# A change to a kernel

A Trainium2 kernel in Tile for eight cores. Each change is traced through the code before it is run; then its result is given, and at the end why.

## The inputs

From the reference program:

~~~python
kernel_name = 'mk_prb_d1_jaxref_r4_a6d52a'
~~~

The reference program's inputs, by name, type and shape, before any split over the cores:

~~~text
L0_attn_x: bfloat16 [1, 4096, 256]
L0_attn_Wq: bfloat16 [256, 256]
L0_attn_bq: bfloat16 [256]
L0_attn_Wk: bfloat16 [256, 256]
L0_attn_bk: bfloat16 [256]
L0_attn_Wv: bfloat16 [256, 256]
L0_attn_bv: bfloat16 [256]
L0_attn_Wo: bfloat16 [256, 256]
L0_attn_bo: bfloat16 [256]
L0_attn_gamma: bfloat16 [256]
L0_attn_beta: bfloat16 [256]
L0_attn_W1: bfloat16 [256, 1024]
L0_attn_b1: bfloat16 [1024]
L0_attn_W2: bfloat16 [1024, 256]
L0_attn_b2: bfloat16 [256]
L0_ffn_gate_w: bfloat16 [8, 256]
L0_ffn_gate_b: bfloat16 [8]
L0_ffn_up_w: bfloat16 [8, 816, 256]
L0_ffn_up_b: bfloat16 [8, 816]
L0_ffn_gp_w: bfloat16 [8, 816, 256]
L0_ffn_gp_b: bfloat16 [8, 816]
L0_ffn_down_w: bfloat16 [8, 256, 816]
L0_ffn_down_b: bfloat16 [8, 256]
~~~

## The kernel

This version passes the check below. Parts that the changes do not touch are left out, as marked.

~~~python
from concourse.replica_groups import get_cc_xor_peer_info
import concourse.bass as bass
from concourse import mybir
from concourse.dve_ops import TENSOR_MUL_SAT, TENSOR_TENSOR_REDUCE_ADD_MIN
FP = mybir.dt.float32
BF = mybir.dt.bfloat16
I32 = mybir.dt.int32
I16 = mybir.dt.int16
U32 = mybir.dt.uint32
ACT = mybir.ActivationFunctionType
ALU = mybir.AluOpType
AX = mybir.AxisListType
ENG = mybir.EngineType
NEG = -1e30
BIG = 3.0e38
DIRECT = 6
def input_shard_spec():
    return {}
def kernel(tc, ins, outs):
    nc = tc.nc
    x = ins["L0_attn_x"][0]
    out = outs[0][0]
    D, T, E, F, FF = 256, 512, 8, 816, 1024
    scale = 32.0 ** -0.5
    why = "the core index is in range(8)"
    with tc.sbuf_pool(name="const", bufs=1) as cp, \
         tc.sbuf_pool(name="work", bufs=2) as wp, \
         tc.psum_pool(name="psS", bufs=2) as psS, \
         tc.psum_pool(name="psA", bufs=2) as psA, \
         tc.psum_pool(name="psM", bufs=4) as psM:
        def ps(pool=psM):
            return pool.tile([128, 512], FP, name="mm", tag="mm")
        def psb(pool=psM):
            return pool.tile([128, 1024], BF, name="mmb", tag="mm")
        ident = cp.tile([128, 128], BF, name="ident")
        nc.gpsimd.memset(ident[:], 0.0)
        nc.gpsimd.affine_select(out=ident[:], in_=ident[:], compare_op=ALU.not_equal, fill=1.0,
                                base=0, pattern=[[-1, 128]], channel_multiplier=1)
        mhalf = cp.tile([128, 8], FP, name="mhalf")
        nc.gpsimd.memset(mhalf[:], -0.5)
        pid_s = nc.sync.partition_id()
        own = cp.tile([128, 4, D], BF, name="x_own")
        halo = cp.tile([128, D], BF, name="x_halo")
        lstart = nc.s_assert_within(pid_s * T - (pid_s > 0) * 64, 0, 4032, skip_runtime_bounds_check_because=why)
        rstart = nc.s_assert_within(pid_s * T + T - (pid_s > 6) * 64, 0, 4032, skip_runtime_bounds_check_because=why)
        nc.sync.dma_start(out=own[:], in_=x[bass.ds(pid_s * T, T), :].rearrange("(t p) d -> p t d", p=128))
        nc.sync.dma_start(out=halo[0:64, :], in_=x[bass.ds(lstart, 64), :])
        nc.sync.dma_start(out=halo[64:128, :], in_=x[bass.ds(rstart, 64), :])
        W = {}
        def load_w(n):
            W[n] = cp.tile([128, 2, D], BF, name=n)
            nc.sync.dma_start(out=W[n][:], in_=ins["L0_attn_" + n][:, :].rearrange("(k p) n -> p k n", p=128))
        for n in ("Wk", "Wq", "Wv"):
            load_w(n)
        w1 = cp.tile([128, 2, FF], BF, name="w1")
        w2 = cp.tile([128, 8, D], BF, name="w2")
        two = "(a b) -> a b"
        RQ, RK, RV, RGW, NA = 0, 2, 4, 6, 22
        rowa = cp.tile([NA, 128], BF, name="rowa")
        for at, n, src in ((RGW, 16, ins["L0_ffn_gate_w"][:, :].rearrange("e (k b) -> (e k) b", b=128)),
                           (RK, 2, ins["L0_attn_bk"][:].rearrange(two, b=128)),
                           (RQ, 2, ins["L0_attn_bq"][:].rearrange(two, b=128)),
                           (RV, 2, ins["L0_attn_bv"][:].rearrange(two, b=128))):
            nc.scalar.dma_start(out=rowa[at:at + n, :], in_=src)
        gbb = cp.tile([128, 1, E], BF, name="gbb")
        nc.scalar.dma_start(out=gbb[:, 0, :], in_=ins["L0_ffn_gate_b"][None, :].broadcast_to([128, E]))
        gT, uT, dT = [], [], []
        dL = cp.tile([128, E, D], BF, name="dL")
        for e in range(E):
            g = cp.tile([128, 2, F], BF, name=f"gT{e}")
            u = cp.tile([128, 2, F], BF, name=f"uT{e}")
            d = cp.tile([128, 6, D], BF, name=f"dT{e}")
            nc.sync.dma_start_transpose(out=g[:], in_=ins["L0_ffn_gp_w"][e])
            nc.sync.dma_start_transpose(out=u[:], in_=ins["L0_ffn_up_w"][e])
            if e == 0:
                load_w("Wo")
                nc.sync.dma_start_transpose(out=dL[:].rearrange("p e d -> p (e d)").rearrange("p (o n) -> p o n", o=1),
                                            in_=ins["L0_ffn_down_w"][:, :, 688:816].rearrange("e d f -> (e d) f"))
            nc.sync.dma_start_transpose(out=d[:], in_=ins["L0_ffn_down_w"][e][:, 0:768])
            gT.append(g); uT.append(u); dT.append(d)
            if e == 1:
                nc.sync.dma_start(out=w1[:], in_=ins["L0_attn_W1"][:, :].rearrange("(k p) n -> p k n", p=128))
                nc.sync.dma_start(out=w2[:], in_=ins["L0_attn_W2"][:, :].rearrange("(k p) n -> p k n", p=128))
        wq, wk, wv, wo = W["Wq"], W["Wk"], W["Wv"], W["Wo"]
        def down_w(e, m, k):
            return dT[e][:, m, k * 128:(k + 1) * 128] if m < 6 else dL[:, e, k * 128:(k + 1) * 128]
        ones = cp.tile([128, 128], BF, name="ones")
        nc.vector.memset(ones[:], 1.0)
        zero = cp.tile([128, 128], BF, name="zero")
        nc.vector.memset(zero[:], 0.0)
        tri = cp.tile([128, 128], BF, name="tri")
        nc.vector.memset(tri[:], 1.0)
        masks = cp.tile([128, 3, 256], BF, name="masks")
        nc.vector.memset(masks[:], 0.0)
        tab = cp.tile([128, 9, 64], BF, name="tab")
# ... lines 96 to 186 stand in the diff
                for k in range(2):
                    nc.tensor.matmul(p[:, m * 128:(m + 1) * 128], wk[:, k, m * 128:(m + 1) * 128], xnT[:, k, 512:640],
                                     start=k == 0, stop=k == 1)
            for m in range(2):
                nc.scalar.activation(kT[:, m, 512:640], p[:, m * 128:(m + 1) * 128], ACT.Identity, bias=cola[:, RK + m:RK + m + 1])
        def values(j):
            p = ps(psA)
            for k in range(2):
                nc.tensor.matmul(p[:, 0:D], xnT[:, k, j * 128:(j + 1) * 128], wv[:, k, :], start=k == 0, stop=k == 1)
# ... lines 196 to 245 stand in the diff
        nc.vector.memset(ubr[:], 0.0)
        gpb = ins["L0_ffn_gp_b"]
        nc.gpsimd.dma_start(out=ubr[0:E, :], in_=ins["L0_ffn_up_b"][:, :])
        for at, n, src in ((RGP, 48, gpb[:, 0:768].rearrange("e (m b) -> e m b", b=128)),
                           (RGP + 48, 8, gpb[:, 688:816]),
                           (RD, 16, ins["L0_ffn_down_b"][:, :].rearrange("e (k b) -> (e k) b", b=128)),
                           (R1, 8, ins["L0_attn_b1"][:].rearrange(two, b=128)),
                           (RG, 2, ins["L0_attn_gamma"][:].rearrange(two, b=128)),
                           (RB, 2, ins["L0_attn_beta"][:].rearrange(two, b=128))):
            nc.gpsimd.dma_start(out=rowb[at:at + n, :], in_=src)
        bc = cp.tile([128, 4, D], BF, name="bc")
        for i, n in ((3, "bo"), (1, "beta"), (2, "b2"), (0, "gamma")):
            nc.gpsimd.dma_start(out=bc[:, i, :], in_=ins["L0_attn_" + n][None, :].broadcast_to([128, D]))
        yT = []
        for e in range(2):
            yT.append(cp.tile([128, 2, 512], BF, name=f"yT{e}"))
# ... lines 262 to 270 stand in the diff
            nc.vector.memset(dL[0:80, :, :], 0.0)
        hints = "an expert gets at most one slot per token"
        offs = {}
        def extents(e):
            offs[e] = nc.values_load(cnt[0:1, 1, e:e + 1], engines=[ENG.DVE if e >= DIRECT else ENG.Pool], min_val=0, max_val=1024,
                                     skip_runtime_bounds_check_because=hints)
            for eng, et in ((nc.tensor, ENG.PE), (nc.scalar, ENG.Activation), (nc.vector, ENG.DVE)):
                n = nc.values_load(cnt[0:1, 0, e:e + 1], engines=[et], min_val=1, max_val=512,
                                   skip_runtime_bounds_check_because=hints)
                eng.move_shape([eng.shape_register(e)], [[(1, n)]])
                if et == ENG.PE:
                    eng.move_shape([eng.shape_register(8 + e)], [[(0, n)]])
                if et == ENG.Activation:
                    eng.move_shape([eng.shape_register(8 + e), eng.shape_register(16 + e)], [[(1, n), (512, 4)], [(1, n), (512, 3)]])
        def pe(ap, e):
            return ap.shape_from_register(nc.tensor.shape_register(e))
        def ac(ap, e):
            return ap.shape_from_register(nc.scalar.shape_register(e))
        def dv(ap, e):
            return ap.shape_from_register(nc.vector.shape_register(e))
        xres = cp.tile([128, 4, D], FP, name="xres")
        bow = cp.tile([128, 1, D], FP, name="bow")
        bowr = cp.tile([128, D], BF, name="bowr")
        nc.vector.memset(bowr[:], 0.0)
        pair = cp.tile([128, 128], BF, name="pair")
        nc.vector.memset(pair[:], 0.0)
        nc.vector.memset(pair[0:1, :], 1.0)
        nc.vector.memset(pair[32:33, :], 1.0)
        def residuals():
            p = ps(psA)
            for k in range(2):
                nc.tensor.matmul(p[:, 0:D], colab[:, RV + k:RV + k + 1].broadcast_to([128, 128]), wo[:, k, :], start=k == 0, stop=k == 1)
            nc.vector.tensor_tensor(out=bow[0:64, 0, :], in0=p[0:64, 0:D], in1=bc[0:64, 3, :], op=ALU.add)
            nc.vector.tensor_copy(bowr[0:1, :], bow[0:1, 0, :])
            nc.vector.tensor_copy(bowr[32:33, :], bow[32:33, 0, :])
            nc.vector.tensor_tensor(out=bowr[32:33, :], in0=bow[32:33, 0, :], in1=bowr[32:33, :], op=ALU.subtract)
            nc.gpsimd.tensor_tensor(out=bc[:, 2, :], in0=bc[:, 2, :], in1=bc[:, 1, :], op=ALU.add)
            for t in range(4):
                nc.gpsimd.tensor_tensor(out=xres[:, t, :], in0=own[:, t, :], in1=bc[:, 2, :], op=ALU.add)
        z = cp.tile([128, 4, D], BF, name="z")
        P, PT, oo, last = {}, {}, {}, {}
        def scores(t, g):
            mi = 0 if t == 0 else (2 if t == 3 else 1)
            if g == 0:
# ... lines 315 to 329 stand in the diff
                p = psb(psA)
                for h in range(8):
                    nc.tensor.transpose(p[:, h * 128:(h + 1) * 128], P[t][:, h, kt * 128:(kt + 1) * 128], ident[:])
                (nc.vector.tensor_copy if kt == 0 else nc.scalar.copy)(PT[t][:, kt, :, :], p[:].rearrange("p (h q) -> p h q", h=8))
        def pv(t):
            O = ps(psA)
            for h in range(8):
                for kt in range(2):
                    nc.tensor.matmul(O[:, h * 33:(h + 1) * 33], PT[t][:, kt, h, :], v[:, t + kt, h, :],
                                     start=kt == 0, stop=kt == 1)
            Ov = O[:, 0:264].rearrange("p (h d) -> p h d", h=8)
            rc = wp.tile([128, 8, 1], FP, name="rc")
            nc.vector.reciprocal(rc[:], Ov[:, :, 32:33])
            oo[t] = wp.tile([128, 8, 32], BF, name="o")
            nc.vector.tensor_tensor(out=oo[t][:], in0=Ov[:, :, 0:32], in1=rc[:].broadcast_to([128, 8, 32]), op=ALU.mult)
        oT = {}
        def turn(t):
            oT[t] = wp.tile([128, 2, 128], BF, name="oT")
            p = psb(psA)
            of = oo[t][:].rearrange("p h d -> p (h d)")
            for k in range(2):
                nc.tensor.transpose(p[:, k * 128:(k + 1) * 128], of[:, k * 128:(k + 1) * 128], ident[:])
            nc.vector.tensor_copy(oT[t][:], p[:, 0:256].rearrange("p (k q) -> p k q", k=2))
        def proj(t):
            p = ps(psA)
            nc.tensor.matmul(p[:, 0:D], ident[:], xn[:, t, :], start=True, stop=False)
            nc.tensor.matmul(p[:, 0:D], pair[:], bowr[:], start=False, stop=False)
            for k in range(2):
                nc.tensor.matmul(p[:, 0:D], oT[t][:, k, :], wo[:, k, :], start=False, stop=k == 1)
            held[t] = (p,) + ln_stats(lambda i: p[:, 0:D], 1, "2")
        held = {}
        def norm(t):
            p, mv2, rs2 = held.pop(t)
            nc.vector.tensor_scalar(z[:, t, :], p[:, 0:D], mv2[:, 0, 0:1], rs2[:, 0:1], ALU.subtract, ALU.mult)
            x1 = wp.tile([128, D], FP, name="x1", bufs=1)
            nc.gpsimd.tensor_tensor(out=x1[:], in0=z[:, t, :], in1=bc[:, 0, :], op=ALU.mult)
            nc.gpsimd.tensor_tensor(out=xres[:, t, :], in0=x1[:], in1=xres[:, t, :], op=ALU.add)
        x1T = cp.tile([128, 2, 512], BF, name="x1T", tag="xT")
        hT = cp.tile([128, 8, 512], BF, name="hT")
        def ffn_in(k):
            p = psb(psA)
            for t in range(4):
                nc.tensor.transpose(p[:, t * 128:(t + 1) * 128], z[:, t, k * 128:(k + 1) * 128], ident[:])
            nc.vector.tensor_scalar(x1T[:, k, :], p[:, 0:512], col(RG + k), col(RB + k), ALU.mult, ALU.add)
        def ffn_up(m, on_act=0):
            p = psS.tile([128, 512], FP, name="S")
            for k in range(2):
                nc.tensor.matmul(p[:], w1[:, k, m * 128:(m + 1) * 128], x1T[:, k, :], start=k == 0, stop=k == 1)
            if on_act:
                nc.scalar.activation(hT[:, m, :], p[:], ACT.Identity, bias=col(R1 + m))
            else:
                nc.vector.tensor_scalar(hT[:, m, :], p[:], col(R1 + m), None, ALU.add)
        def gelu(t):
            q = slice(t * 128, t * 128 + 128)
            with tc.issue_after(last["silu"]):
                last["gelu"] = nc.scalar.activation(hT[:, :, q], hT[:, :, q], ACT.Gelu).ins
        Yp = cp.tile([128, 2, 1536], BF, name="Yp")
        xg, hh = {}, {}
        Pe = {}
        def pick(e):
            extents(e)
            Pe[e] = wp.tile([128, 4, 512], BF, name="Pe")
            for t in range(4):
                nc.vector.tensor_scalar(dv(Pe[e][:, t, :], e), dv(iota[:, 0:512], e), posl[:, t, e:e + 1], None, ALU.is_equal)
        def gather(e):
            xg[e] = wp.tile([128, 2, 512], BF, name="xg")
            for k in range(2):
                p = ps()
                for t in range(4):
                    nc.tensor.matmul(pe(p[:], e), xn[:, t, k * 128:(k + 1) * 128], pe(Pe[e][:, t, :], e), start=t == 0, stop=t == 3)
                nc.scalar.activation(ac(xg[e][:, k, :], e), ac(p[:], e), ACT.Copy)
            hh[e] = wp.tile([128, 7, 512], BF, name="hh", bufs=3)
        gs = {}
        def gate(e, m):
            c0 = m * 128 if m < 6 else 688
            pg = ps()
            for k in range(2):
                nc.tensor.matmul(pe(pg[:], e), gT[e][:, k, c0:c0 + 128], pe(xg[e][:, k, :], e), start=k == 0, stop=k == 1)
            gs[e, m] = wp.tile([128, 512], BF, name="gs", bufs=3)
            nc.scalar.activation(ac(gs[e, m][:], e), ac(pg[:], e), ACT.Identity,
                                 bias=col(RGP + (e * 6 + m if m < 6 else 48 + e)))
        def glu(e, m):
# ... lines 412 to 416 left out
            pu = ps()
            nc.tensor.matmul(pe(pu[:], e), ubr[:, c0:c0 + 128],
                             ident[:, e:e + 1].broadcast_to([128, 512]).shape_from_register(nc.tensor.shape_register(8 + e)),
# ... lines 420 to 423 left out
        def silu(e, b=2):
            for h in range(2):
                if b in (h, 2):
                    q = hh[e][:, 0:4, :] if h == 0 else hh[e][:, 4:7, :]
                    with tc.issue_after(last["gelu"] if "gelu" in last else last["exp"]):
                        last["silu"] = nc.scalar.activation(ac(q, 8 * (h + 1) + e), ac(q, 8 * (h + 1) + e), ACT.Silu).ins
        def down(e):
            for k in range(2):
                p = ps()
                for m in range(7):
                    nc.tensor.matmul(pe(p[:], e), down_w(e, m, k), pe(hh[e][:, m, :], e), start=m == 0, stop=m == 6)
                if k == 0 or e == 7:
                    nc.vector.tensor_scalar(dv(yT[e][:, k, :], e), dv(p[:], e), col(RD + 2 * e + k), None, ALU.add)
                else:
                    nc.scalar.activation(ac(yT[e][:, k, :], e), ac(p[:], e), ACT.Identity, bias=col(RD + 2 * e + k))
            if e < DIRECT:
                nc.gpsimd.tensor_copy(Yp[:, :, bass.ds(offs[e], 512)], yT[e][:])
        def pack(e):
            nc.vector.tensor_copy(Yp[:, :, bass.ds(offs[e], 512)], yT[e][:])
        meta = cp.tile([128, 2, 4, 3], BF, name="meta")
        gp = cp.tile([128, 2, 4], FP, name="gp")
        ms = cp.tile([128, 8, 4], FP, name="ms")
        C = []
        ex = cp.tile([128, 4, E], FP, name="ex")
        def soft():
            nc.vector.tensor_tensor(out=ex[:], in0=top[:], in1=top[:, :, 0:1].broadcast_to([128, 4, E]), op=ALU.subtract)
            nc.scalar.activation(ex[:], ex[:], ACT.Exp)
        def weights():
            Z = cp.tile([128, 4], FP, name="Z")
            nc.vector.tensor_reduce(out=Z[:], in_=ex[:], axis=AX.X, op=ALU.add)
            nc.vector.scalar_tensor_tensor(Z[:], Z[:], 1e-20, ex[:, :, 0], ALU.mult, ALU.add)
            nc.vector.tensor_tensor(out=Z[:], in0=Z[:], in1=ex[:, :, 1], op=ALU.add)
            nc.vector.reciprocal(Z[:], Z[:])
            for t in range(4):
                nc.vector.memset(meta[:, :, t, 0:1], 128.0 * t)
            for r in range(2):
                nc.vector.tensor_copy(meta[:, r, :, 1], iotap[:].broadcast_to([128, 4]))
                nc.vector.tensor_tensor(out=meta[:, r, :, 2], in0=ex[:, :, r], in1=Z[:], op=ALU.mult)
            for r in range(2):
                nc.vector.tensor_tensor(out=M[:, r], in0=M[:, r], in1=pos[:], op=ALU.mult)
                nc.vector.tensor_reduce(out=gp[:, r], in_=M[:, r], axis=AX.X, op=ALU.add)
            nc.vector.tensor_scalar(gp[:], gp[:], -1.0, None, ALU.add)
        pm = {}
        P2 = {}
        def mark(i):
            P2[i] = wp.tile([128, 1024], BF, name="P2", bufs=1)
            nc.vector.tensor_scalar(P2[i][:], iota[:], gp[:, i // 4, i % 4:i % 4 + 1], None, ALU.is_equal)
        def slots(i):
            if i == 0:
                pm[0] = ps(psA)
                nc.tensor.matmul(pm[0][:, 0:32], zero[:], ident[:, 0:32], start=True, stop=False, skip_group_check=True)
            for c in range(8):
                nc.tensor.matmul(pm[0][:, c * 4:c * 4 + 3], P2[i][:, c * 128:(c + 1) * 128], meta[:, i // 4, i % 4, :],
                                 start=False, stop=i == 7, skip_group_check=True)
            if i == 7:
                nc.vector.tensor_copy(ms[:, :, 0:3], pm[0][:, 0:32].rearrange("p (c f) -> p c f", c=8)[:, :, 0:3])
                nc.vector.tensor_tensor(out=ms[:, :, 3], in0=ms[:, :, 0], in1=ms[:, :, 1], op=ALU.add)
        def spread(c):
            if c % 4 == 0:
                C.append(wp.tile([128, 4, 512], BF, name="C", tag="P"))
            nc.vector.tensor_scalar(C[c // 4][:, c % 4, :], iota[:, 0:512], ms[:, c, 3:4], ms[:, c, 2:3], ALU.is_equal, ALU.mult)
        yn = []
        po = {}
        fin = cp.tile([128, 4, D], BF, name="fin", tag="kT")
        def rows(h):
            yn.append(cp.tile([128, 4, D], BF, name=f"yn{h}", tag=("qT", "z")[h]))
            p = psb()
            for c in range(4):
                for k in range(2):
                    nc.tensor.transpose(p[:, (c * 2 + k) * 128:(c * 2 + k + 1) * 128],
                                        Yp[:, k, (h * 4 + c) * 128:(h * 4 + c + 1) * 128], ident[:])
            nc.vector.tensor_copy(yn[h][:], p[:].rearrange("p (c d) -> p c d", c=4))
        def third(t, pairs):
            n = len(pairs)
            if t not in po:
                po[t], parts[t] = ps(psA) if t < 2 else psS.tile([128, 512], FP, name="S"), 0
            first = parts[t] == 0
            parts[t] += 1
            for k, (a, b) in enumerate(pairs):
                nc.tensor.matmul(po[t][:, 0:D], a, b, start=first and k == 0, stop=parts[t] == 3 and k == n - 1)
            if parts[t] == 3:
                nc.vector.tensor_tensor(out=fin[:, t, :], in0=po[t][:, 0:D], in1=xres[:, t, :], op=ALU.add)
        parts = {}
        def combine(t, h):
            third(t, [(C[h][:, c, t * 128:(t + 1) * 128], yn[h][:, c, :]) for c in range(4)])
        def ffn_down(t):
            third(t, [(hT[:, k, t * 128:(t + 1) * 128], w2[:, k, :]) for k in range(8)])
        def warm(n):
            if 0 not in po:
# ... lines 513 to 519 stand in the diff
            a, b = a.split(), b.split()
            i = j = 0
            while i < len(a) or j < len(b):
                if j >= len(b) or (i < len(a) and i * len(b) <= j * len(a)):
                    w = a[i]
                    i += 1
                else:
                    w = b[j]
# ... lines 528 to 534 stand in the diff
            run("T2 S31 V2 S32 O2 S33 W2", "m20 m21 m22 m23")
            run("s0 s1 T3 Z2 p3 V3 D0 O3 D1 Y W3 Z3", "m24 m25 m26 s2 G3 m30 m31")
            run("D2 k0 l0 k1 l1 k2", "m32 m33 p4 m34 s30 G4 m35 m36 m40 m41")
            run("s31 m42 l2 k3 D3 m43 l3 k4 p5 m44 s40 l4 k5 G5 m45 m46 l5 k6")
            run("m50 s41 m51 l6 k7 m52 D4 p6 l7 i0 m53 i1 s50 G6 m54 f0 m55 f11 m56 f2")
            run("m60 s51 m61 f31 m62 D5 p7 m63 f4 G7 m64 f51 m65 f6 m66", "c0 c1")
            run("m70 s6 f71 m71 c2 g1 m72 g2 D6 g2 c3 m73 g2 b6 m74 c4 g2 m75 g1 m76 g2 s7 A0")
            run("D7 b7 B00 B10 B20 B30 e0 e1 e2 e3 c5 c6 c7 A1 d0 B01 d1 B11 d2 B21 d3 B31")
        every = [wp.tile([128, 8, D], BF, name=f"every{t}", tag="PT") for t in range(2)] + \
                [wp.tile([128, 8, D], BF, name=f"every{t}", tag="hh", bufs=3) for t in (2, 3)]
        ov = out[:, :].rearrange("(r t p) d -> t p r d", t=4, p=128)
        with tc.collective(replica_groups=[list(range(8))], shared_outs=[a[:] for a in every], sems=4) as cc:
            for arm in tc.SwitchCoreId([ENG.Pool, ENG.SP], n=128):
                node, me = arm.node_id_4, arm.logical
                rank, home = me % 8, me - me % 8
                if rank:
                    to = get_cc_xor_peer_info(me, rank, node_id_4=node)
                    for t in range(4):
                        cc.remote_dma(every[t][:, rank, :], fin[:, t, :], remote_sem=cc.sems[t], pid=to.peer_pid,
                                      routing_id=to.peer_routing_id, dma_engine_mask=to.peer_dma_mask)
                else:
                    cc.wait_entry_barrier(synchronizes=[])
                    total = sum(get_cc_xor_peer_info(home + r, r, node_id_4=node).peer_dma_mask.bit_count() for r in range(1, 8))
                    for t in range(4):
                        nc.gpsimd.tensor_copy(every[t][:, 0, :], fin[:, t, :])
                        cc.wait_inc(cc.sems[t], total, acquire=[every[t][:]])
                        nc.sync.dma_start(out=ov[t], in_=every[t][:])
~~~

## The check

Each version is built for the chip and then run in the instruction-level simulator with its race detector on. The run must end, and the outputs must be finite and agree with the reference within bounds. A version can fail by a data race, a semaphore race, a deadlock, NaN or inf, wrong values, a read of memory that it has not written, or a refusal by the build. The simulator fills memory that was never written with NaN and refuses most reads of bytes that still belong to an earlier tile. Tile gives a tile its slot at its first write; tiles of one tag take their slots in the order in which the code first writes them, while other ready work may be reordered; a deadlock over slots is found when the kernel is built.

## Change 1, to the kernel above

~~~diff
--- before.py
+++ after.py
@@ -96,91 +96,96 @@
         nc.vector.memset(tab[:], 0.0)
         nc.vector.memset(tab[:, 0, :], NEG)
         nc.vector.memset(tab[:, 8, :], NEG)
-        pid_v = nc.gpsimd.partition_id()
-        for i in range(3):
+        for i in (0, 1, 2):
             nc.gpsimd.affine_select(out=masks[:, i, :], in_=masks[:, i, :], compare_op=ALU.is_ge, fill=NEG,
                                     base=0, pattern=[[1, 256]], channel_multiplier=-1)
             nc.gpsimd.affine_select(out=masks[:, i, :], in_=masks[:, i, :], compare_op=ALU.is_ge, fill=NEG,
                                     base=128, pattern=[[-1, 256]], channel_multiplier=1)
-            if i == 0:
-                nc.gpsimd.tensor_tensor(out=masks[:, 0, 0:64], in0=masks[:, 0, 0:64],
-                                        in1=tab[:, bass.ds(pid_v, 1), :], op=ALU.add)
-        def ln_stats(src, n, nm):
+        pid_v = nc.gpsimd.partition_id()
+        nc.gpsimd.tensor_tensor(out=masks[:, 0, 0:64], in0=masks[:, 0, 0:64],
+                                in1=tab[:, bass.ds(pid_v, 1), :], op=ALU.add)
+        nc.gpsimd.tensor_tensor(out=masks[:, 2, 192:256], in0=masks[:, 2, 192:256],
+                                in1=tab[:, bass.ds(pid_v + 1, 1), :], op=ALU.add)
+        iota8 = cp.tile([128, 1, E], FP, name="iota8")
+        nc.gpsimd.iota(iota8[:], pattern=[[0, 1], [1, E]], base=0, channel_multiplier=0, allow_small_or_imprecise_dtypes=True)
+        nc.gpsimd.affine_select(out=tri[:], in_=tri[:], compare_op=ALU.is_ge, fill=0.0,
+                                base=0, pattern=[[1, 128]], channel_multiplier=-1)
+        iotap = cp.tile([128, 1], FP, name="iotap")
+        nc.gpsimd.iota(iotap[:], pattern=[[0, 1]], base=0, channel_multiplier=1, allow_small_or_imprecise_dtypes=True)
+        iota = cp.tile([128, 1024], I16, name="iota")
+        nc.gpsimd.iota(iota[:], pattern=[[1, 1024]], base=0, channel_multiplier=0)
+        eps = cp.tile([128, 1], FP, name="eps")
+        nc.vector.memset(eps[:], 1e-5)
+        def stats(src, n, nm):
             st = wp.tile([128, n, 6], FP, name="st" + nm)
             mv = wp.tile([128, n, 2], FP, name="mv" + nm)
             for i in range(n):
                 nc.vector.bn_stats(out=st[:, i, :], in_=src(i))
             for i in range(n):
                 nc.vector.bn_aggr(out=mv[:, i, :], in_=st[:, i, :])
-            rs = wp.tile([128, n], FP, name="rs" + nm)
+            return mv, wp.tile([128, n], FP, name="rs" + nm)
+        def ln_stats(src, n, nm):
+            mv, rs = stats(src, n, nm)
             nc.gpsimd.tensor_scalar(rs[:], mv[:, :, 1], 1e-5, None, ALU.add)
             nc.gpsimd.tensor_tensor(out=rs[:], in0=rs[:], in1=mhalf[:, 0:n], op=ALU.pow)
             return mv, rs
-        with tc.high_priority():
-            mv, rs = ln_stats(lambda i: own[:, i, :] if i < 4 else halo[:], 5, "1")
+        xT = cp.tile([128, 2, 512], BF, name="xT")
+        cola = cp.tile([128, NA], FP, name="cola")
+        colab = cp.tile([128, NA], BF, name="colab")
+        qb = cp.tile([128, 2], FP, name="qb")
+        gwT = colab[:, RGW:RGW + 16].rearrange("p (e k) -> p k e", k=2)
         xn = cp.tile([128, 5, D], BF, name="xn")
-        for i in (4, 0, 1, 2, 3):
-            src = own[:, i, :] if i < 4 else halo[:]
-            nc.vector.tensor_scalar(xn[:, i, :], src, mv[:, i, 0:1], rs[:, i:i + 1], ALU.subtract, ALU.mult)
-        nc.gpsimd.tensor_tensor(out=masks[:, 2, 192:256], in0=masks[:, 2, 192:256],
-                                in1=tab[:, bass.ds(pid_v + 1, 1), :], op=ALU.add)
-        nc.gpsimd.affine_select(out=tri[:], in_=tri[:], compare_op=ALU.is_ge, fill=0.0,
-                                base=0, pattern=[[1, 128]], channel_multiplier=-1)
-        iota8 = cp.tile([128, 1, E], FP, name="iota8")
-        nc.gpsimd.iota(iota8[:], pattern=[[0, 1], [1, E]], base=0, channel_multiplier=0, allow_small_or_imprecise_dtypes=True)
-        iotap = cp.tile([128, 1], FP, name="iotap")
-        nc.gpsimd.iota(iotap[:], pattern=[[0, 1]], base=0, channel_multiplier=1, allow_small_or_imprecise_dtypes=True)
-        iota = cp.tile([128, 1024], I16, name="iota")
-        nc.gpsimd.iota(iota[:], pattern=[[1, 1024]], base=0, channel_multiplier=0)
-        xT = cp.tile([128, 2, 512], BF, name="xT")
+        xnT = cp.tile([128, 2, 640], BF, name="xnT")
+        v = cp.tile([128, 5, 8, 33], BF, name="v")
+        nc.vector.memset(v[:, :, :, 32:33], 1.0)
+        pre = tc.manual_schedule(engines={ENG.PE, ENG.DVE})
+        pre.__enter__()
         for k in range(2):
             p = psb(psA)
             for t in range(4):
                 nc.tensor.transpose(p[:, t * 128:(t + 1) * 128], own[:, t, k * 128:(k + 1) * 128], ident[:])
             nc.scalar.copy(xT[:, k, :], p[:, 0:512])
-        cola = cp.tile([128, NA], FP, name="cola")
-        colab = cp.tile([128, NA], BF, name="colab")
-        p = psb(psA)
-        nc.tensor.transpose(p[:, 0:NA], rowa[:], ident[0:NA, 0:NA])
-        nc.vector.tensor_copy(cola[:], p[:, 0:NA])
-        nc.vector.tensor_copy(colab[:], p[:, 0:NA])
-        qb = cp.tile([128, 2], FP, name="qb")
+        prow = psS.tile([128, 1024], BF, name="S")
+        nc.tensor.transpose(prow[:, 0:NA], rowa[:], ident[0:NA, 0:NA])
+        mv, rs = stats(lambda i: own[:, i, :] if i < 4 else halo[:], 5, "1")
+        nc.scalar.activation(rs[:], mv[:, :, 1], ACT.Sqrt, bias=eps[:])
+        nc.vector.tensor_copy(cola[:], prow[:, 0:NA])
+        nc.vector.tensor_copy(colab[:], prow[:, 0:NA])
         nc.vector.tensor_scalar(qb[:], cola[:, RQ:RQ + 2], scale, None, ALU.mult)
-        gwT = colab[:, RGW:RGW + 16].rearrange("p (e k) -> p k e", k=2)
-        pgate = ps(psA)
+        pgate = psS.tile([128, 512], FP, name="S")
         for t in range(4):
             for k in range(2):
                 nc.tensor.matmul(pgate[:, t * E:(t + 1) * E], xT[:, k, t * 128:(t + 1) * 128], gwT[:, k, :],
                                  start=k == 0, stop=k == 1)
         for k in range(2):
             nc.tensor.matmul(pgate[:, 32:40], ones[:], gwT[:, k, :], start=k == 0, stop=k == 1)
-        xnT = cp.tile([128, 2, 640], BF, name="xnT")
-        for k in range(2):
-            p = psb()
-            for t in range(4):
-                nc.tensor.transpose(p[:, t * 128:(t + 1) * 128], xn[:, t, k * 128:(k + 1) * 128], ident[:])
-            nc.tensor.transpose(p[:, 512:640], xn[:, 4, k * 128:(k + 1) * 128], ident[:])
-            if k == 0:
-                nc.vector.tensor_copy(xnT[:, k, 64:576], p[:, 0:512])
-                nc.vector.tensor_copy(xnT[:, k, 0:64], p[:, 512:576])
-                nc.vector.tensor_copy(xnT[:, k, 576:640], p[:, 576:640])
-            else:
-                nc.scalar.copy(xnT[:, k, 64:576], p[:, 0:512])
-                nc.scalar.copy(xnT[:, k, 0:64], p[:, 512:576])
-                nc.scalar.copy(xnT[:, k, 576:640], p[:, 576:640])
+        nc.vector.reciprocal(rs[:], rs[:])
+        pxn = [psb(), psb()]
+        for i in (4, 0, 1, 2, 3):
+            src = own[:, i, :] if i < 4 else halo[:]
+            nc.vector.tensor_scalar(xn[:, i, :], src, mv[:, i, 0:1], rs[:, i:i + 1], ALU.subtract, ALU.mult)
+            for k in range(2):
+                to = pxn[k][:, 64 + i * 128:192 + i * 128] if i < 4 else \
+                    pxn[k][:, 0:640].rearrange("p (a b) -> p a b", b=64)[:, 0:10:9, :]
+                nc.tensor.transpose(to, xn[:, i, k * 128:(k + 1) * 128], ident[:])
+            if i in (1, 3):
+                c = slice(0, 320) if i == 1 else slice(320, 640)
+                nc.vector.tensor_copy(xnT[:, 0, c], pxn[0][:, c])
+                nc.scalar.copy(xnT[:, 1, c], pxn[1][:, c])
         qT = cp.tile([128, 2, 512], BF, name="qT")
         kT = cp.tile([128, 2, 640], BF, name="kT")
-        for m in range(2):
-            p = ps()
-            for k in range(2):
-                nc.tensor.matmul(p[:], wk[:, k, m * 128:(m + 1) * 128], xnT[:, k, 0:512], start=k == 0, stop=k == 1)
-            nc.scalar.activation(kT[:, m, 0:512], p[:], ACT.Identity, bias=cola[:, RK + m:RK + m + 1])
-            p = ps()
-            for k in range(2):
-                nc.tensor.matmul(p[:], wq[:, k, m * 128:(m + 1) * 128], xnT[:, k, 64:576], start=k == 0, stop=k == 1)
-            nc.scalar.activation(qT[:, m, :], p[:], ACT.Identity, bias=qb[:, m:m + 1], scale=scale)
-        v = cp.tile([128, 5, 8, 33], BF, name="v")
-        nc.vector.memset(v[:, :, :, 32:33], 1.0)
+        def queries_keys(m, h):
+            p = ps(psA)
+            c = h * 256
+            for k in range(2):
+                nc.tensor.matmul(p[:, 0:256], wk[:, k, m * 128:(m + 1) * 128], xnT[:, k, c:c + 256], start=k == 0, stop=k == 1)
+            for k in range(2):
+                nc.tensor.matmul(p[:, 256:512], wq[:, k, m * 128:(m + 1) * 128], xnT[:, k, c + 64:c + 320], start=k == 0, stop=k == 1)
+            nc.scalar.activation(kT[:, m, c:c + 256], p[:, 0:256], ACT.Identity, bias=cola[:, RK + m:RK + m + 1])
+            if h == 0:
+                nc.vector.tensor_scalar(qT[:, m, c:c + 256], p[:, 256:512], scale, qb[:, m:m + 1], ALU.mult, ALU.add)
+            else:
+                nc.scalar.activation(qT[:, m, c:c + 256], p[:, 256:512], ACT.Identity, bias=qb[:, m:m + 1], scale=scale)
         def late_keys():
             p = ps(psA)
             for m in range(2):
@@ -196,50 +201,60 @@
             nc.scalar.copy(v[:, j, :, 0:32], p[:, 0:D].rearrange("p (h d) -> p h d", h=8))
         lg = cp.tile([128, 4, E], FP, name="lg")
         G = cp.tile([128, 1, E], FP, name="G")
-        nc.vector.tensor_copy(G[:, 0, :], pgate[:, 32:40])
-        nc.vector.tensor_tensor(out=lg[:], in0=G[:].broadcast_to([128, 4, E]), in1=mv[:, 0:4, 0:1].broadcast_to([128, 4, E]), op=ALU.mult)
-        nc.vector.tensor_tensor(out=lg[:], in0=pgate[:, 0:32].rearrange("p (t e) -> p t e", t=4), in1=lg[:], op=ALU.subtract)
-        rs3 = rs[:].rearrange("p (t o) -> p t o", o=1)[:, 0:4, :]
-        nc.vector.tensor_tensor(out=lg[:], in0=lg[:], in1=rs3.broadcast_to([128, 4, E]), op=ALU.mult)
-        nc.vector.tensor_tensor(out=lg[:], in0=lg[:], in1=gbb[:].broadcast_to([128, 4, E]), op=ALU.add)
         top = cp.tile([128, 4, 8], FP, name="top")
         idx = cp.tile([128, 4, 8], U32, name="idx")
-        for t in range(4):
-            nc.vector.max(out=top[:, t, :], in_=lg[:, t, :])
-        for t in range(4):
-            nc.vector.max_index(idx[:, t, :], top[:, t, :], lg[:, t, :])
         idf = cp.tile([128, 4, 2], FP, name="idf")
-        nc.vector.tensor_copy(idf[:], idx[:, :, 0:2])
         M = cp.tile([128, 2, 4, E], FP, name="M")
         L = cp.tile([128, 2, 4, E], FP, name="L")
-        i8 = iota8[:].broadcast_to([128, 4, E])
-        for r in range(2):
-            ir = idf[:, :, r:r + 1].broadcast_to([128, 4, E])
-            nc.vector.tensor_tensor(out=M[:, r], in0=i8, in1=ir, op=ALU.is_equal)
-            nc.vector.tensor_tensor(out=L[:, r], in0=i8, in1=ir, op=ALU.is_gt)
         sel = cp.tile([128, 2, 4, E], BF, name="sel")
-        nc.vector.tensor_tensor(out=sel[:, 0], in0=M[:, 0], in1=M[:, 1], op=ALU.add)
-        nc.vector.tensor_tensor(out=sel[:, 1], in0=L[:, 0], in1=L[:, 1], op=ALU.add)
-        p = ps(psA)
-        pos_ps = p[:, 0:32].rearrange("p (t e) -> p t e", t=4)
-        nc.tensor.matmul(p[:, 0:32], tri[:], sel[:, 0].rearrange("p t e -> p (t e)"), start=True, stop=False, skip_group_check=True)
-        for s in range(1, 4):
-            nc.tensor.matmul(p[:, s * E:32], ones[:], sel[:, 0, 0:4 - s].rearrange("p t e -> p (t e)"),
-                             start=False, stop=s == 3, skip_group_check=True)
-        p2 = ps(psA)
-        for r in range(2):
-            for t in range(4):
-                nc.tensor.matmul(p2[:, r * E:(r + 1) * E], ones[:], sel[:, r, t, :], start=t == 0, stop=t == 3)
         cnt = cp.tile([128, 2, E], I32, name="cnt")
-        nc.vector.tensor_scalar(cnt[:, 0, :], p2[:, 0:E], 1.0, None, ALU.max)
-        nc.vector.tensor_copy(cnt[:, 1, :], p2[:, E:2 * E])
         pos = cp.tile([128, 4, E], FP, name="pos")
         posl = cp.tile([128, 4, E], FP, name="posl")
-        nc.vector.tensor_copy(pos[:], pos_ps)
-        nc.vector.tensor_tensor(out=posl[:], in0=pos[:], in1=sel[:, 0], op=ALU.mult)
-        nc.vector.tensor_scalar(posl[:], posl[:], -1.0, None, ALU.add)
-        offb = p2[:, E:2 * E].rearrange("p (o e) -> p o e", o=1).broadcast_to([128, 4, E])
-        nc.vector.tensor_tensor(out=pos[:], in0=offb, in1=pos[:], op=ALU.add)
+        def route(part):
+            if part == 0:
+                nc.vector.tensor_copy(G[:, 0, :], pgate[:, 32:40])
+                nc.vector.tensor_tensor(out=lg[:], in0=G[:].broadcast_to([128, 4, E]), in1=mv[:, 0:4, 0:1].broadcast_to([128, 4, E]), op=ALU.mult)
+                nc.vector.tensor_tensor(out=lg[:], in0=pgate[:, 0:32].rearrange("p (t e) -> p t e", t=4), in1=lg[:], op=ALU.subtract)
+                rs3 = rs[:].rearrange("p (t o) -> p t o", o=1)[:, 0:4, :]
+                nc.vector.tensor_tensor(out=lg[:], in0=lg[:], in1=rs3.broadcast_to([128, 4, E]), op=ALU.mult)
+                nc.vector.tensor_tensor(out=lg[:], in0=lg[:], in1=gbb[:].broadcast_to([128, 4, E]), op=ALU.add)
+            elif part == 1:
+                for t in range(4):
+                    nc.vector.max(out=top[:, t, :], in_=lg[:, t, :])
+                for t in range(4):
+                    nc.vector.max_index(idx[:, t, :], top[:, t, :], lg[:, t, :])
+                nc.vector.tensor_copy(idf[:], idx[:, :, 0:2])
+            elif part == 2:
+                i8 = iota8[:].broadcast_to([128, 4, E])
+                for r in range(2):
+                    ir = idf[:, :, r:r + 1].broadcast_to([128, 4, E])
+                    nc.vector.tensor_tensor(out=M[:, r], in0=i8, in1=ir, op=ALU.is_equal)
+                    nc.vector.tensor_tensor(out=L[:, r], in0=i8, in1=ir, op=ALU.is_gt)
+                nc.vector.tensor_tensor(out=sel[:, 0], in0=M[:, 0], in1=M[:, 1], op=ALU.add)
+                nc.vector.tensor_tensor(out=sel[:, 1], in0=L[:, 0], in1=L[:, 1], op=ALU.add)
+            elif part == 3:
+                p = ps()
+                pr[:] = p[:, 0:32].rearrange("p (t e) -> p t e", t=4), p[:, 32:32 + 2 * E]
+                nc.tensor.matmul(p[:, 0:32], tri[:], sel[:, 0].rearrange("p t e -> p (t e)"), start=True, stop=False, skip_group_check=True)
+                for s in range(1, 4):
+                    nc.tensor.matmul(p[:, s * E:32], ones[:], sel[:, 0, 0:4 - s].rearrange("p t e -> p (t e)"),
+                                     start=False, stop=s == 3, skip_group_check=True)
+                for r in range(2):
+                    for t in range(4):
+                        nc.tensor.matmul(p[:, 32 + r * E:32 + (r + 1) * E], ones[:], sel[:, r, t, :], start=t == 0, stop=t == 3,
+                                         skip_group_check=True)
+            else:
+                pos_ps, p2 = pr
+                nc.vector.tensor_scalar(cnt[:, 0, :], p2[:, 0:E], 1.0, None, ALU.max)
+                nc.vector.tensor_copy(cnt[:, 1, :], p2[:, E:2 * E])
+                nc.vector.tensor_copy(pos[:], pos_ps)
+                nc.vector.tensor_tensor(out=posl[:], in0=pos[:], in1=sel[:, 0], op=ALU.mult)
+                nc.vector.tensor_scalar(posl[:], posl[:], -1.0, None, ALU.add)
+                offb = p2[:, E:2 * E].rearrange("p (o e) -> p o e", o=1).broadcast_to([128, 4, E])
+                nc.vector.tensor_tensor(out=pos[:], in0=offb, in1=pos[:], op=ALU.add)
+        pr = []
+        route(0)
+        pre.__exit__(None, None, None)
         RG, RB, R1, RD, RGP, NB = 0, 2, 4, 12, 28, 84
         rowb = cp.tile([NB, 128], BF, name="rowb")
         ubr = cp.tile([128, F], BF, name="ubr")
@@ -262,9 +277,10 @@
             nc.vector.memset(yT[e][:], 0.0)
         yT = [yT[e % 2] for e in range(E)]
         colb = cp.tile([128, NB], FP, name="colb")
-        p = psb(psA)
-        nc.tensor.transpose(p[:, 0:NB], rowb[:], ident[0:NB, 0:NB])
-        nc.vector.tensor_copy(colb[:], p[:, 0:NB])
+        def columns():
+            p = psb()
+            nc.tensor.transpose(p[:, 0:NB], rowb[:], ident[0:NB, 0:NB])
+            nc.vector.tensor_copy(colb[:], p[:, 0:NB])
         def col(r):
             return colb[:, r:r + 1]
         def trim():
@@ -315,15 +331,16 @@
                 P[t] = wp.tile([128, 8, 256], BF, name="P")
             mx = wp.tile([128, 2], FP, name="mx", bufs=4)
             S = psS.tile([128, 2, 256], FP, name="S")
-            r = 32 * g
             for o in range(2):
-                nc.tensor.matmul(S[:, o, :], qT[r:r + 32, o, t * 128:(t + 1) * 128],
-                                 kT[r:r + 32, o, t * 128:t * 128 + 256], start=True, stop=True)
+                m, r = divmod(2 * g + o, 4)
+                r *= 32
+                nc.tensor.matmul(S[:, o, :], qT[r:r + 32, m, t * 128:(t + 1) * 128],
+                                 kT[r:r + 32, m, t * 128:t * 128 + 256], start=True, stop=True)
             for o in range(2):
                 low = wp.tile([128, 256], FP, name="low", bufs=4)
                 nc.vector.custom_op(TENSOR_TENSOR_REDUCE_ADD_MIN, out=low[:], in0=S[:, o, :], in1=masks[:, mi, :],
                                     s0=BIG, s1=-1.0, accum_out=mx[:, o:o + 1])
-                last["exp"] = nc.scalar.activation(P[t][:, o * 4 + g, :], low[:], ACT.Exp, bias=mx[:, o:o + 1], scale=-1.0).ins
+                last["exp"] = nc.scalar.activation(P[t][:, 2 * g + o, :], low[:], ACT.Exp, bias=mx[:, o:o + 1], scale=-1.0).ins
         def flip(t):
             PT[t] = wp.tile([128, 2, 8, 128], BF, name="PT")
             for kt in range(2):
@@ -513,7 +530,7 @@
                 po[0], parts[0] = ps(psA), 0
             for _ in range(n):
                 nc.tensor.matmul(po[0][:, 0:D], ident[:], xn[:, 0, :], start=True, stop=True, skip_group_check=True)
-        steps = {"g": warm, "S": scores, "T": flip, "V": pv, "O": turn, "W": proj, "Z": norm, "R": residuals, "X": soft, "Y": weights,
+        steps = {"a": queries_keys, "r": route, "u": columns, "g": warm, "S": scores, "T": flip, "V": pv, "O": turn, "W": proj, "Z": norm, "R": residuals, "X": soft, "Y": weights,
                  "q": values, "K": late_keys, "i": ffn_in, "f": ffn_up, "d": ffn_down, "p": pick, "G": gather, "m": glu,
                  "s": silu, "D": down, "k": mark, "l": slots, "c": spread, "N": trim, "A": rows, "B": combine, "e": gelu, "b": pack}
         def run(a, b=""):
@@ -528,7 +545,7 @@
                     j += 1
                 steps[w[0]](*[int(c) for c in w[1:]])
         with tc.manual_schedule(engines={ENG.PE, ENG.DVE}):
-            run("S00 S01 q0 S02 q1 S03 p0 R X")
+            run("a00 a10 S00 S01 q0 r1 S02 a01 r2 r3 S03 a11 q1 r4 u p0 R X")
             run("S10 T0 S11 V0 q2 S12 O0 S13 W0 q3 S20 Z0",
                 "G0 p1 m00 m01 m02 m03 G1 m04 m05 m06")
             run("T1 S21 V1 K S22 O1 S23 W1 q4 S30 Z1", "N p2 m10 m11 m12 m13 m14 G2 m15 m16")
~~~

### Trace

1. Hunks in order.
- Mask block: the affine_selects and Pool adds on `masks` are regrouped. `iota8`, `tri`, `iotap` and `iota` move earlier. A new `eps` [128,1] is added.
- `stats` is split out of `ln_stats`. The first `rs` now comes from ACT Sqrt plus a DVE reciprocal.
- `pre`, a manual schedule of PE and DVE, is opened. `prow` and `pgate` move to psS (tag S), and `pxn` takes two psM banks.
- The xn transposes are interleaved with normalisation. xnT is copied in two column halves.
- `queries_keys(m, h)` puts keys and queries in one psA bank.
- Routing becomes `route(0..4)`, with both count results in one psM bank. `columns` uses psM.
- `scores`: the head of `o` changes from column block `o`, row `32*g`, to `divmod(2*g+o, 4)`. The P index changes to match.
- The step table and first run string change.

2. Masks and constants. `pid_v` is now read after the three loops, before both adds. Indices `pid_v` and `pid_v + 1` reach 7 and 8, and `tab` has 9 rows. All operands are SBUF, so Pool may use them. `eps` is written by `nc.vector.memset(eps[:], 1e-5)` before the Sqrt reads it. This closes.

3. `rs`: is the value still (var+eps)^-0.5? `nc.scalar.activation(rs[:], mv[:, :, 1], ACT.Sqrt, bias=eps[:])` gives the root, and `nc.vector.reciprocal(rs[:], rs[:])` inverts it before the first `xn` line. The DVE order is bn_aggr, cola/colab copies, qb, reciprocal. ACT needs only bn_aggr, so there is no cycle. The gate matmuls need `colab` (DVE, earlier) and `xT` (ACT), so PE can go on.

4. PSUM slots in `pre`. psA holds the two xT banks, freed by `nc.scalar.copy`. psS holds `prow` (freed by the cola/colab copies) and `pgate` (freed in `route(0)`, still inside `pre`). psM holds `pxn[0]` and `pxn[1]`, each 1024 bf16 = 2 KiB. The first `S` takes the slot of `prow`, whose readers precede it. No slot waits on a later instruction.

5. `pxn` columns. First trip i=4: `rearrange(... b=64)[:, 0:10:9, :]` picks blocks 0 and 9, columns 0:64 and 576:640. Each run of 64 bf16 is even and 4-byte aligned, so the pairwise write of a 2-byte transpose lands each element at its address. i=0 writes 64:192 and i=1 writes 192:320; then `c = slice(0, 320)` is fully written. i=2 and i=3 write 320:448 and 448:576; with 576:640 that fills the second slice. While DVE or ACT reads the first half, PE may reach i=2 in the same bank. That is a pair of two engines in one tile, which Tile orders by bank. Values and order hold.

6. `queries_keys`. The key group on columns 0:256 finishes before the query group starts on 256:512. The second start clears bits but not data, and no further key matmul follows, so nothing is lost. For h=0, kT gets 0:256 and qT gets 0:256 from xnT 64:320. For h=1, kT gets 256:512 and qT gets 256:512 from xnT 320:576. ACT and DVE read one bank at h=0; two engines on one tile, ordered. `qb` already includes scale, and `p*scale + qb` matches the ACT form.

7. Order of first reads. `a00 a10 S00`: S00 needs qT 0:128 and kT 0:256, m=0, present. S02 uses m=1, from a10. S10 needs kT 128:384 of m=0, so a01 must precede it, and S12 needs the same columns of m=1, so a11 must precede S12; both stand in the first run. `r1` writes `top` before X. `r4` writes `cnt` and `posl` before p0, and `u` writes `colb` before m00. Every read has an earlier writer.

8. `route(3)`. The position group on columns 0:32 ends at s=3. The count groups on 32:40 and 40:48 then run one after another. Their starts clear the bank's bits after the position sums are complete, so the data stays. `pr[:] = ...` stores two items, and `pos_ps, p2 = pr` unpacks them. All matmuls have K=128, hence one row tile.

9. `scores`. `S = psS.tile([128, 2, 256], FP, name="S")` is 2×256×4 = 2048 bytes per partition: exactly one bank, shared by both o. Old rows: `r = 32 * g` for both o, the same row tile. New rows at g=0: o=0 gives (m, r) = (0, 0), o=1 gives (0, 32). g=1: rows 64 and 96 of m=0. g=2: m=1, rows 0 and 32. g=3: rows 64 and 96. Thus in every call the two matmuls contract 32 partitions each and sit in different row tiles of the array.

10. Does the P order stay right? Head 2g+o lies at column block (2g+o)//4, row 32·((2g+o)%4), and P is written at `2 * g + o`. `pv` uses h with `v[:, t + kt, h, :]`, so values agree. The index side is right.

11. Is anything between the two matmuls of a call? The loop issues o=0 and o=1 back to back:
`nc.tensor.matmul(S[:, o, :], qT[r:r + 32, m, ...], kT[r:r + 32, m, ...], start=True, stop=True)`.
The DVE reads come only after both, and no wait separates the pair. The outputs cover all 128 partitions, hence all four quadrants of the bank, at columns 0:256 and 256:512. The Trainium skill's TensorE page says that matmuls in different row groups run concurrently, with starts a few ns apart. Its PSUM page says that different row tiles may not access one bank at the same time, and that disjoint columns do not help since the hazard is per bank × quadrant. The measured result is a collision error at four or more fp32 columns; here there are 256.

12. Could Tile order the pair? It serializes same-bank pairs of two engines; two TensorE instructions get queue order only, which does not suffice across row tiles. In-order start and completion do not keep the two streams from overlapping. Nothing closes this suspicion: two unordered TensorE writes to one PSUM bank, first at S00 and again in every scores call.

13. Remaining places. `flip` transposes use K=128. The rowa and rowb transposes are alone in their banks. Lines left out in `glu` are untouched by this change.

14. Weighing. The slot, column and routing rewrites trace clean. The head renumbering is right in values but puts row tiles 0/32 or 64/96 into one bank without an order, on every schedule. The forecast is a PSUM bank conflict reported by the race check at the first scores call. The remaining doubt is whether the detector models row-tile concurrency.

Verdict before the run: it fails with a data race (chance of passing: 12 in 100).

### Result

The version failed with a data race.

~~~text
concourse.bass_interp.WorkerRaceCondition: Worker process crashed during simulation: 1 (exit code 1), 2 (exit code 1), 3 (exit code 1), 4 (exit code 1), 5 (exit code 1), 6 (exit code 1), 7 (exit code 1), 8 (exit code 1)
Worker 1 raised bass_rust.PsumBankConflict: PSUM bank conflict (core 0): PE WRITE(S_383) and the earlier PE WRITE(S_383) both use PSUM bank 0, partitions 0-31, and nothing orders them: the earlier instruction is PE instruction #76 and engine PE is only synchronized with PE instructions through #66. PSUM collision: two Tensor Engine matmuls from different row tiles (stationary operands at SBUF partitions 0 and 32, tiling mode 32x128) write the same PSUM bank quadrant (partitions 0-127 and 0-127) without ordering. The PE array runs different row tiles of one tiling mode concurrently; on trn2 thi [cut]
Prior Instruction I-384 :  PE Matmult out=[dt.float32@S_383_set:[[512, 128], [1, 256]]] in=[dt.bfloat16@kT_310_set:[[1280, 32], [1, 256]], dt.bfloat16@qT_309_set:[[1024, 32], [1, 128]]] start_tensor_calc=True stop_tensor_calc=True tile_size=(32, 128) tile_position=(0, 0) ldweights=False  layer=timed_kernel
Current Instruction I-385 :  PE Matmult out=[dt.float32@S_383_set+256:[[512, 128], [1, 256]]] in=[dt.bfloat16@kT_310_set+40960:[[1280, 32], [1, 256]], dt.bfloat16@qT_309_set+32768:[[1024, 32], [1, 128]]] start_tensor_calc=True stop_tensor_calc=True tile_size=(32, 128) tile_position=(32, 0) ldweights=False  update:S[PE_88]+=2 layer=timed_kernel
Prior Instruction Traceback:
File "kernel.py", line 548, in kernel
run("a00 a10 S00 S01 q0 r1 S02 a01 r2 r3 S03 a11 q1 r4 u p0 R X")
File "kernel.py", line 546, in run
steps[w[0]](*[int(c) for c in w[1:]])
File "kernel.py", line 337, in scores
nc.tensor.matmul(S[:, o, :], qT[r:r + 32, m, t * 128:(t + 1) * 128],
~~~

## Trying a fix

Steps 9 to 11 found it: at S00, I-384 (PE #76, o=0, row 0) and I-385 (o=1, row 32, kT offset 40960 = 32 × 1280) share the bank of S_383. Both heads of a call need one row tile: m = o, r = 32*g, with P written at 4*o + g.

~~~diff
--- before.py
+++ after.py
@@ -333,6 +333,5 @@
             S = psS.tile([128, 2, 256], FP, name="S")
             for o in range(2):
-                m, r = divmod(2 * g + o, 4)
-                r *= 32
+                m, r = o, 32 * g
                 nc.tensor.matmul(S[:, o, :], qT[r:r + 32, m, t * 128:(t + 1) * 128],
                                  kT[r:r + 32, m, t * 128:t * 128 + 256], start=True, stop=True)
@@ -341,5 +340,5 @@
                 nc.vector.custom_op(TENSOR_TENSOR_REDUCE_ADD_MIN, out=low[:], in0=S[:, o, :], in1=masks[:, mi, :],
                                     s0=BIG, s1=-1.0, accum_out=mx[:, o:o + 1])
-                last["exp"] = nc.scalar.activation(P[t][:, 2 * g + o, :], low[:], ACT.Exp, bias=mx[:, o:o + 1], scale=-1.0).ins
+                last["exp"] = nc.scalar.activation(P[t][:, 4 * o + g, :], low[:], ACT.Exp, bias=mx[:, o:o + 1], scale=-1.0).ins
         def flip(t):
             PT[t] = wp.tile([128, 2, 8, 128], BF, name="PT")
~~~

Each pair now starts at one row, so queue order suffices, and a bank returns to scores only after its DVE reads. Head 4*o + g matches its column block and row. S00 needs both m blocks, which a00 and a10 write first; a01 and a11 precede S10. No slot or space is added. The remaining risk is a fault later in the rearranged schedule that the first stop hid. Chance of passing: 88 in 100.

The patched version passed the check.

The pass confirms that equal start rows in each `scores` call remove the conflict, and that the rest of the changed schedule meets the check; the patched version was not run on a chip. The patch cures the fault and gives up the adjacent-head numbering `2 * g + o` and the overlap of a call's two row tiles. One row tile is not the only cure: a bank per head would also do. psS, psA and psM already take all eight banks, so each call would then use both psS slots. That way is untested.

## Why change 1 failed

The deciding rule stands in the message and in the Trainium skill's PSUM page: different row tiles of one tiling mode may not write one bank quadrant without ordering. Tile adds none between two TensorE instructions beyond queue order. Before the change, `r = 32 * g` protected these lines by giving both heads of a call one row tile. A chip would be harmed: the skill reports a measured error 1004 at four or more fp32 columns, and each write here has 256.

The trace in hindsight. The forecast before the run was right. Steps 9, 11 and 12 decided it, and they hold.

Step 14 left open whether the detector models row-tile concurrency; the message settles that it does. The patched version differs from the failing one only in `scores`, so its pass also bears out, in the simulator, what steps 2 to 6 and step 8 conclude on masks, slots, `pxn` columns, `queries_keys` and routing.

Step 7 reads the m blocks by the new numbering. In the patched version S00 already needs m=1 as well, and the order `a00 a10 S00` still supplies it. Step 13 leaned on `glu` lines that are left out, though the diff does not touch them.

To carry over. When a change renumbers heads or slices so that matmul operands start at other SBUF partitions, list the row tile of each matmul writing one PSUM bank. Unordered writes from different row tiles to one quadrant of that bank can collide even at disjoint columns.
